# A change to a kernel

A Trainium2 kernel in raw Bass. Each change is traced through the code before it is run; then its result is given, and at the end why.

## The inputs

From the reference program:

~~~python
kernel_name = 'mk_gnn_resnorm_d4_gnn_r8_0df0b2'
~~~

The reference program's inputs, by name, type and shape:

~~~text
x: float32 [12500, 48]
src: int32 [400000]
dst: int32 [400000]
edge_attr_32: float32 [400000, 32]
edge_attr_40: float32 [400000, 40]
edge_weight: float32 [400000]
node_type_119: int32 [12500]
node_vec: float32 [12500]
L0_gnn_W1: float32 [128, 128]
L0_gnn_b1: float32 [128]
L0_gnn_W2: float32 [128, 48]
L0_gnn_b2: float32 [48]
L1_gnn_W: float32 [48, 48]
L1_gnn_b: float32 [48]
L2_gnn_W: float32 [48, 48]
L2_gnn_b: float32 [48]
L3_gnn_W1: float32 [48, 40]
L3_gnn_b1: float32 [48]
L3_gnn_W2: float32 [48, 48]
L3_gnn_b2: float32 [48]
L3_gnn_emb: float32 [119, 32]
L3_gnn_adaptW: float32 [32, 32]
L3_gnn_gamma: float32 [48]
L3_gnn_beta: float32 [48]
~~~

## The kernel

This version passes the check below. Parts that the changes do not touch are left out, as marked.

~~~python
import concourse.bass as bass
from concourse import mybir
from concourse.alu_op_type import AluOpType as ALU
from contextlib import ExitStack
import math
F32, BF16, F16, I32, I16 = mybir.dt.float32, mybir.dt.bfloat16, mybir.dt.float16, mybir.dt.int32, mybir.dt.int16
ACT = mybir.ActivationFunctionType
AX = mybir.AxisListType.X
ds = bass.ds
P = 128
CT = 5
NCH = 5
GT = CT * NCH
WN = 32
SPLIT = 3
WK = SPLIT * WN
WD = 6
SC = 3
ST = SC * CT
DT = GT - ST
GE = GT * P
CE = CT * P
F = 48
H0 = 128
EA, EB = 32, 40
NTYPE, G = 119, 32
BW = H0 + G
YW = F + G
F2 = 2 * F
LOW = 4096.0
BUILT = 5
MW = F + 1
CUTOFF = 6.0
LN_EPS = 1e-5
# ... lines 35 to 50 stand in the diff
        self.NT = e // P
        self.NG = e // GE
        assert self.NG * GE == e and self.NG <= P
        self.NB = -(-n // P)
        self.NP = self.NB * P
        self.NR = self.NP // WN
        assert self.NR <= ROUND_BIT
        assert sum(GROUPS) == self.NG
        self.begin = [sum(GROUPS[:q]) for q in range(PARTS)]
        self.TAIL = -(-(GROUPS[-1] * GT + self.NB) // RT)
        self.steps = GROUPS[1:] + (self.TAIL,)
        self.step0 = [sum(self.steps[:q]) for q in range(PARTS)]
        assert all(n * GT + self.NB <= k * RT for n, k in zip(GROUPS, self.steps))
        self.NS = sum(self.steps)
        self.ZT = -(-self.NS * RT // self.NG)
        self.TT = self.ZT * self.NG
        assert DT + 3 <= LINE
        assert P * self.TT < 1 << 24 and max(self.steps) <= P
        self.HB = self.NB // 2
        assert self.NB % 2 == 0 and self.HB * WD <= BANK and DT * WD <= P
        self.ND = -(-self.NP // WD)
        self.CB = max(k for k in range(1, 8) if self.NB % k == 0)
        self.NC = self.NB // self.CB
def links(eng, sem, base=0):
    count = [0]
    def link(ins):
        count[0] += 1
        ins.then_inc(sem, 1)
        eng.wait_ge(sem, base + count[0])
    return link
def bc(ap, shape):
    return ap.to_broadcast(shape)
def gnn(nc, a, out):
    pl = Plan(*a["size"])
    N, E, NT, NG, NB, NP = pl.N, pl.E, pl.NT, pl.NG, pl.NB, pl.NP
    def dram(name, shape, dt=F32):
        return nc.dram_tensor(name, shape, dt, kind="Internal").ap()
    d = dict(
# ... lines 89 to 98 left out
        htab=dram("htab", [NP, SPLIT, MW], BF16),
        gates=dram("gates", [P, NT, F]),
        hist=dram("hist", [P, PARTS, CT * NB]),
        order=dram("order", [P * pl.TT, OW]),
        blocks=dram("blocks", [pl.NS, len(RB) + 1, LINE], I32),
    )
    ctx = ExitStack()
    with ctx:
# ... lines 107 to 120 left out
            mult=sb("mult", [P, NB]),
# ... lines 122 to 125 left out
        assert 2 * NB * MW <= NP
# ... lines 127 to 164 left out
def prologue(nc, pl, a, d, r, ps):
    NT, NG, E, NB = pl.NT, pl.NG, pl.E, pl.NB
# ... lines 167 to 172 left out
    with Stage(nc, "pro") as s:
# ... lines 174 to 236 left out
        def _(dve):
# ... lines 238 to 258 left out
            link(v.tensor_tensor(hi[:, :], hi[:, :], lo[:, :], ALU.subtract))
# ... lines 260 to 264 left out
            link(v.tensor_scalar(rnd[:, 1:2], rnd[:, 0:1], float(-WN), float(pl.NP), ALU.mult, ALU.add))
# ... lines 266 to 277 left out
            link(v.tensor_tensor(rowf[:, 2, :], rowf[:, 1, :], rowf[:, 0, :], ALU.subtract))
# ... lines 279 to 282 left out
            for c in range(4, NC):
                types(c)
                if c == 4:
# ... lines 286 to 288 left out
                    link(v.tensor_tensor(thi[:, :], thi[:, :], tlo[:, :], ALU.subtract))
                if c == 5:
                    link(v.tensor_reduce(tlim[:, 0:1], thi[:, :], AX, ALU.max))
                    link(v.tensor_scalar(tcount[:, 0:1], tlim[:, 0:1], float(2 ** 10 // WD + 1), None, ALU.mult))
                    link(v.tensor_copy(out1[:, DT:DT + 1], tcount[:, 0:1]))
                    link(v.tensor_scalar(out1[:, DT:DT + 1], out1[:, DT:DT + 1], 10, None, ALU.arith_shift_right))
                if c == 6:
                    link(v.tensor_copy(tcount[:, 0:1], out1[:, DT:DT + 1]))
                    link(v.tensor_scalar(tcount[:, 0:1], tcount[:, 0:1], 1.0, float(pl.ND), ALU.add, ALU.min))
                    link(v.tensor_tensor(tcount[:, 0:1], tcount[:, 0:1], rnd[:, 0:1], ALU.max))
                    link(v.tensor_scalar(tlim[:, 0:1], tcount[:, 0:1], float(-WD), float(pl.ND * WD), ALU.mult, ALU.add))
# ... lines 300 to 323 left out
        def _(act):
# ... lines 325 to 338 left out
            for c in range(NC):
                k = c % 2
                rows = slice(c * CN, (c + 1) * CN)
# ... lines 342 to 377 left out
def chunk_cols(c):
    return slice(c * CT, (c + 1) * CT)
def chunk_edges(c):
    return slice(c * CE, (c + 1) * CE)
def pass0(nc, pl, a, d, r, ps):
    NG, NB, NT = pl.NG, pl.NB, pl.NT
# ... lines 384 to 390 left out
    with Stage(nc, "l0") as s:
# ... lines 392 to 479 left out
        def _(dve):
# ... lines 481 to 492 left out
            def one_hot(g, c):
                v.tensor_tensor(lhs[0:WN, chunk_edges(c)], bc(nid[:, c:c + 1], [WN, CE]), dstb[:, ds((g % 2) * GE + c * CE, CE)], ALU.is_equal).then_inc(oht_ready, 1)
# ... lines 495 to 502 left out
            for part in range(PARTS):
              with dve.Fori(pl.begin[part], pl.begin[part] + GROUPS[part]) as g:
# ... lines 505 to 514 left out
                v.tensor_tensor(drel[:, :].rearrange("p (c t) -> p c t", t=CT), dcolf[:, :].rearrange("p (c t) -> p c t", t=CT),
                                bc(base.rearrange("p o c -> p c o"), [P, NCH, CT]), ALU.subtract).then_inc(self_rel, 1)
                v.tensor_copy(slof[:, :], slo[:, :]).then_inc(self_sd, 1)
                v.tensor_copy(shif[:, :], shi[:, :]).then_inc(self_sd, 1)
                def source_digits(c):
                    v.tensor_tensor(hlo[:, c, :, :], bc(count_row[:, None, :], [P, CT, P]),
                                    bc(slof[:, chunk_cols(c)].rearrange("p (t o) -> p t o", o=1), [P, CT, P]), ALU.is_equal)
                    v.tensor_tensor(hhi[:, c, :, :], bc(count_row[:, None, 0:NB], [P, CT, NB]),
                                    bc(shif[:, chunk_cols(c)].rearrange("p (t o) -> p t o", o=1), [P, CT, NB]), ALU.is_equal).then_inc(hs_ready, 1)
                def by_edge(steps, i):
                    dve.wait_ge(self_rel, steps)
                    dve.wait_ge(ohe_ready, i * 2 + 1)
                    v.tensor_tensor(ohe[:, :, :], bc(count_row[:, None, 0:WN], [P, GT, WN]),
                                    bc(drel[:, :].rearrange("p (t o) -> p t o", o=1), [P, GT, WN]), ALU.is_equal).then_inc(ohe_ready, 1)
                    dve.wait_ge(ohe_ready, i * 2 + 2)
                    v.tensor_copy(oheb[:, :, :, :].rearrange("p c t n -> p (c t) n"), ohe[:, :, :]).then_inc(ohe_ready, 1)
                with dve.Fori(0, rounds) as k:
# ... lines 532 to 545 left out
                    v.tensor_scalar(nid[:, :], nid[:, :], float(WN), None, ALU.add).then_inc(self_nid, 1)
# ... lines 547 to 558 left out
                with dve.Fori(0, rounds) as k:
                    w = before + k
                    v.tensor_tensor(drel[:, :], drel[:, :], bc(count_row[:, WN:WN + 1], [P, GT]), ALU.subtract).then_inc(self_rel, 1)
# ... lines 562 to 570 left out
              dve.wait_ge(hist_out, (part + 1) * 16)
              add = links(dve, self_hist, part * CT)
              v.tensor_copy(hist[:, :], hsrc).then_inc(hist_copied, 1)
              dve.wait_ge(hist_copied, part + 1)
# ... lines 575 to 578 left out
        def _(pe):
# ... lines 580 to 584 left out
            for part in range(PARTS):
              with pe.Fori(pl.begin[part], pl.begin[part] + GROUPS[part]) as g:
# ... lines 587 to 617 left out
                pe.wait_ge(hist_free, part + 1)
# ... lines 619 to 625 left out
        def _(act):
# ... lines 627 to 632 left out
            for part in range(PARTS):
              with act.Fori(pl.begin[part], pl.begin[part] + GROUPS[part]) as g:
# ... lines 635 to 643 left out
              act.wait_ge(hist_copied, part + 1)
              act.nop(nofuse=True)
              act.dma_start(d["hist"][:, part, :], hist[:, :]).then_inc(hist_out, 16)
            act.wait_ge(hist_out, (PARTS + 1) * 16)
# ... lines 648 to 653 left out
def per_block(column, count):
    return bc(column.rearrange("p (b o) -> p b o", o=1), [P, count, F])
def epilogue0(nc, pl, a, d, r, ps):
# ... lines 657 to 660 left out
    with Stage(nc, "e0") as s:
# ... lines 662 to 714 left out
        def _(pool):
# ... lines 716 to 718 left out
            def add_bias(c):
                b, k = runs[c]
                g.tensor_tensor(bias[:, c % 2, 0:k, :], bc(b2[:, None, :], [P, k, F]), per_block(r["indeg"][:, b:b + k], k), ALU.mult).then_inc(self_bias, 1)
# ... lines 722 to 730 left out
            for c in range(n + 1):
                if c < n:
                    scale_rows(c)
                if c:
# ... lines 735 to 738 left out
                    g.tensor_tensor(rest[:, (c - 1) % 2, 0:k, :], y[:, b:b + k, :], r["yhm"][:, b:b + k, 0:F], ALU.subtract).then_inc(rest_made, 1)
        @block.scalar
        def _(act):
# ... lines 742 to 744 left out
            for c in range(n + 5):
# ... lines 746 to 755 left out
                if c < n:
                    b, k = runs[c]
                    nc.scalar.activation(acc[0:F2, b * P:(b + k) * P], bc(none[0:F2, :], [F2, k * P]), ACT.Copy).then_inc(cleared, 1)
# ... lines 759 to 770 left out
        def _(dve):
# ... lines 772 to 788 left out
            link(v.tensor_tensor(rowf[:, 2, :], rowf[:, 1, :], rowf[:, 0, :], ALU.subtract))
# ... lines 790 to 803 left out
                b, k = runs[c]
                dve.wait_ge(sq_ready, c + 1)
                v.tensor_reduce(squares[:, b:b + k], sq[:, c % 2, 0:k, :], AX, ALU.add).then_inc(var_ready, 1)
            def scale(c):
                b, k = runs[c]
                xs = x[:, b:b + k, :]
                dve.wait_ge(std_ready, c + 1)
                v.reciprocal(rstd[:, b:b + k], std[:, b:b + k]).then_inc(self_v, 1)
                dve.wait_ge(self_v, c + 1)
                v.tensor_tensor(xs, xs, per_block(rstd[:, b:b + k], k), ALU.mult).then_inc(normed, 1)
            for c in range(n + 2):
                if c < n:
                    centre(c)
                if 1 <= c <= n:
                    variance(c - 1)
                if c >= 2:
                    scale(c - 2)
def load_bodies(eng, who, pl, r, g, starts=()):
    if f"{who}_bodies" not in r["regs"]:
        r["regs"][f"{who}_bodies"] = [eng.alloc_register(f"{who}_bodies{i}") for i in range(3)]
    regs = r["regs"][f"{who}_bodies"]
    eng.load(list(starts) + regs, r["meta1"][0:1, ds(g, 1), DT - len(starts):DT + 3])
    most = pl.NG * pl.ND
    if f"{who}_counts" not in r["kept"]:
        r["kept"][f"{who}_counts"] = [eng.alloc_register(f"{who}_counts{i}") for i in range(2)]
    counts = r["kept"][f"{who}_counts"]
    for count, reg in zip(counts, regs[1:]):
        eng.reg_alu(count, reg, 2 ** most.bit_length() - 1, ALU.bitwise_and)
    limits = [(1, pl.ND), (0, most), (0, most)]
    return [eng.snap(reg, min_val=lo, max_val=hi) for reg, (lo, hi) in zip([regs[0]] + counts, limits)]
def pass1(nc, pl, a, d, r, ps):
# ... lines 835 to 841 stand in the diff
    count_row = ps[:, 2 * BANK:2 * BANK + P]
    packed = ps[0:F2, 3 * BANK:3 * BANK + DT * WD]
    pair = [ps[:, (4 + 2 * k) * BANK:(6 + 2 * k) * BANK].rearrange("p (h x) -> p h x", x=BANK)[:, :, 0:HB * WD] for k in range(2)]
    turned = [ps[0:F, (6 + k) * BANK:(7 + k) * BANK] for k in range(2)]
    PB = BANK // NB
    totals = [ps[:, (4 + q // PB) * BANK + q % PB * NB:(4 + q // PB) * BANK + (q % PB + 1) * NB] for q in range(PARTS)]
    acc = r["acc"]
    LB = 4
    batches = [(b, min(LB, NB - b)) for b in range(0, NB, LB)]
    with Stage(nc, "l1") as s:
        ids = s.sb("ids", [P, 2, GT, 2], I32)
        sd = s.sb("sd", [P, 2, ST, 2], I32)
        rows = s.sb("rows", [P, 2, ST, F])
        ohe = s.sb("ohe", [P, ST, WN])
        nodes = s.sb("nodes", [P, GT])
        digits = s.sb("digits", [P, 2, GT], I32)
        far = s.sb("far", [P, ST + GT])
        near = s.sb("near", [P, DT])
        hi6 = s.sb("hi6", [P, DT])
        lo_d = s.sb("lo_d", [P, DT])
        base4 = s.sb("base4", [P, NG, SC])
        inside = s.sb("inside", [P, DT])
        key = s.sb("key", [P, 2, DT])
        iota_key = s.sb("iota_key", [P, NB * WD], F16)
        hlo = s.sb("hlo", [P, BUILT, P], BF16)
        okey = s.sb("okey", [P, BUILT, NB * WD], BF16)
        adj = s.sb("adj", [P, NB, DT * WD], F16)
        hot = s.sb("hot", [P, NCH, CT, NB], BF16)
        prod = s.sb("prod", [P, NCH, CT, NB])
        rank = s.sb("rank", [P, GT])
# ... lines 872 to 879 left out
        tile_no = s.sb("tile_no", [P, RT])
        first_tile = s.sb("first_tile", [P, PARTS, NB])
        last_tile = s.sb("last_tile", [P, PARTS, NB])
        hist = s.sb("hist", [P, PARTS, CT * NB])
        begun = s.sb("begun", [MOST, PARTS, NB])
        block_no = s.sb("block_no", [MOST, PARTS, RT])
        blk = s.sb("blk", [MOST, PARTS, len(RB) + 1, LINE], I32)
        first_of = s.sb("first_of", [MOST, PARTS * len(RB)])
# ... lines 888 to 890 left out
        tiles = s.sb("tiles", [P, PARTS, NB], I32)
# ... lines 892 to 900 left out
        blk_ready, blk_out = s.sem("blk_ready"), s.sem("blk_out")
        first_found, blk_made = s.sem("first_found"), s.sem("blk_made")
# ... lines 903 to 906 left out
        def _(sp):
# ... lines 908 to 918 left out
            sp.wait_ge(blk_ready, RT + 1)
            for q, (step0, steps) in enumerate(zip(pl.step0, pl.steps)):
                sp.dma_start(d["blocks"][step0:step0 + steps, :, :], blk[0:steps, q, :, :]).then_inc(blk_out, 16)
            sp.wait_ge(blk_out, PARTS * 16)
# ... lines 923 to 945 left out
        def _(pool):
# ... lines 947 to 956 left out
            assert NG % 2 == 1
# ... lines 958 to 963 left out
        def _(dve):
# ... lines 965 to 978 left out
            prep(v.memset(blk[:, :, :, :], 0))
            prep(v.tensor_scalar(tile_p[:, :], r["iota_p"][:, :], float(RT), None, ALU.mult))
            prep(v.tensor_scalar(tile_no[:, :], r["iota_row"][:, 0:RT], tile_p[:, :], None, ALU.add))
            prep(v.tensor_scalar(base4[:, :, :], r["basef"][:, 0:NG, 0:SC], 4.0, None, ALU.mult))
            prep(v.tensor_scalar(r["dbase"][:, :, :], r["dbase"][:, :, :], 16.0, None, ALU.mult))
            for k in range(0, NB * WD, P):
                wide = min(P, NB * WD - k)
                prep(v.tensor_scalar(iota_key[:, k:k + wide], r["iota_row"][:, 0:wide], float(k + 1), None, ALU.add))
            done = 5 + -(-NB * WD // P)
            dve.wait_ge(totals_ready, 1)
            for q in range(PARTS):
                v.tensor_scalar(tiles[:, q, :], totals[q], float(P - 1), None, ALU.add).then_inc(self_prep, 1)
            dve.wait_ge(self_prep, done + PARTS)
            v.tensor_scalar(tiles[:, :, :], tiles[:, :, :], P.bit_length() - 1, None, ALU.arith_shift_right).then_inc(self_prep, 1)
            dve.wait_ge(self_prep, done + PARTS + 1)
            tilesf = prod[:, 0:2, :, :].rearrange("p c t b -> p (c t) b")[:, 0:PARTS, :]
            v.tensor_scalar(tilesf, tiles[:, :, :], 1.0, None, ALU.max).then_inc(self_prep, 1)
            dve.wait_ge(self_prep, done + PARTS + 2)
            for q in range(PARTS):
                v.tensor_tensor_scan(last_tile[:, q, :], ones[:, 0:NB], tilesf[:, q, :], 0.0, ALU.mult, ALU.add).then_inc(self_prep, 1)
            dve.wait_ge(self_prep, done + 2 * PARTS + 2)
            v.tensor_tensor(first_tile[:, :, :], last_tile[:, :, :], tilesf, ALU.subtract).then_inc(self_prep, 1)
            dve.wait_ge(self_prep, done + 2 * PARTS + 3)
            for q in range(PARTS):
                v.tensor_scalar(last_tile[0:1, q, :], first_tile[0:1, q, :], float(P), float(pl.step0[q] * RT * P), ALU.mult, ALU.add).then_inc(first_set, 1)
            dve.wait_ge(count_set, 1)
            dve.sem_inc(acc_added, 1)
            dve.wait_ge(none_set, 1)
            for q, (b, k) in enumerate(batches):
                if q >= 2:
                    dve.wait_ge(lone_turned, q - 1)
                v.tensor_tensor(lone[:, q % 2, 0:k, :], r["x"][:, b:b + k, :], per_block(has_none[:, b:b + k], k), ALU.mult).then_inc(lone_made, 1)
            starts = [dve.alloc_register(f"dense{t}") for t in range(DT)]
            places = [dve.alloc_register(f"place_d{t}") for t in range(DT)]
            spots = [dve.alloc_register(f"place_s{c}") for c in range(SC)]
            step, left, over = (dve.alloc_register(f"window_{k}") for k in ("step", "left", "over"))
            for reg in places + spots:
                dve.reg_mov(reg, 0)
            def add_sums(w):
                dve.wait_ge(acc_ready, w + 1)
                at = [dve.snap(reg, min_val=0, max_val=pl.NP - WN) for reg in spots] + [dve.snap(reg, min_val=0, max_val=pl.ND * WD - WD) for reg in places]
                for i in range(ADDS):
                    dve.wait_ge(acc_added, w * ADDS + i + 1)
# ... lines 1022 to 1028 stand in the diff
                v.tensor_copy(nodes[:, :], mine[:, :, 1]).then_inc(self_id, 1)
                v.tensor_scalar(digits[:, 0, :], mine[:, :, 0], P - 1, None, ALU.bitwise_and).then_inc(self_id, 1)
                v.tensor_scalar(digits[:, 1, :], mine[:, :, 0], P.bit_length() - 1, None, ALU.arith_shift_right).then_inc(self_id, 1)
                dve.wait_ge(self_id, g * 9 + 3)
                dve.sem_inc(ids_used, 1)
                v.tensor_copy(r["lof"][:, ds(g * GT, GT)], digits[:, 0, :]).then_inc(self_id, 1)
                v.tensor_copy(far[:, ST:ST + GT], digits[:, 1, :]).then_inc(self_id, 1)
                v.tensor_copy(lo_d[:, :], digits[:, 0, ST:GT]).then_inc(self_id, 1)
                v.tensor_scalar(hi6[:, :], digits[:, 1, ST:GT], float(WD), 1.0, ALU.mult, ALU.add).then_inc(self_id, 1)
# ... lines 1038 to 1044 stand in the diff
                starts32, rounds, _before, _last = load_group(dve, "dve", pl, r, g)
                bodies, before, last = load_bodies(dve, "dve", pl, r, g, starts)
                dve.reg_mov(step, 0)
                dve.reg_alu(left, rounds, WN, ALU.mult)
                dve.reg_alu(left, left, -WN, ALU.add)
                dve.wait_ge(self_id, g * 9 + 9)
                dve.nop(nofuse=True)
                with dve.Fori(0, bodies) as k:
                    w = before + k
                    dve.wait_ge(self_shift, w * 2 + 1)
                    v.scalar_tensor_tensor(inside[:, :], near[:, :], float(-16 * (WD - 1)), near[:, :], ALU.add, ALU.mult).then_inc(self_key, 1)
                    v.scalar_tensor_tensor(key[:, 0, :], near[:, :], 1.0 / 16, hi6[:, :], ALU.mult, ALU.add).then_inc(self_key, 1)
                    dve.wait_ge(self_key, w * 3 + 2)
                    v.scalar_tensor_tensor(key[:, 1, :], inside[:, :], 0.0, key[:, 0, :], ALU.is_le, ALU.mult).then_inc(self_key, 1)
                    dve.wait_ge(self_key, w * 3 + 3)
                    def one_hots(first, end):
                        for t in range(first, end):
                            dve.wait_ge(built, w * DT + t + 1)
                            v.tensor_scalar(hlo[:, t % BUILT, :], r["iota_row_bf"][:, :], lo_d[:, t:t + 1], None, ALU.is_equal)
                            v.tensor_scalar(okey[:, t % BUILT, :], iota_key[:, :], key[:, 1, t:t + 1], None, ALU.is_equal).then_inc(okey_ready, 1)
                    def blocks(c):
                        dve.wait_ge(rank_done, w * NCH + c + 1)
                        v.tensor_tensor(hot[:, c, :, :], bc(count_row[:, None, 0:NB], [P, CT, NB]),
                                        bc(far[:, ST + c * CT:ST + (c + 1) * CT].rearrange("p (t o) -> p t o", o=1), [P, CT, NB]), ALU.is_equal).then_inc(hot_ready, 1)
                    def counts(c):
                        dve.wait_ge(cum_ready, w * NCH + c + 1)
                        v.tensor_tensor(prod[:, c, :, :], cum, hot[:, c, :, :], ALU.mult).then_inc(cum_read, 1)
                    one_hots(0, 4)
                    blocks(0)
                    blocks(1)
                    one_hots(4, 7)
# ... lines 1076 to 1081 left out
                    v.tensor_tensor(ohe[:, :, :], bc(count_row[:, None, 0:4 * WN:4], [P, ST, WN]),
                                    bc(far[:, 0:ST].rearrange("p (t o) -> p t o", o=1), [P, ST, WN]), ALU.is_equal).then_inc(ohe_ready, 1)
                    counts(2)
                    for t in range(DT):
                        dve.reg_alu(places[t], starts[t], 0, ALU.add)
                        dve.reg_alu(starts[t], starts[t], WD, ALU.add)
                    for c in range(SC):
                        dve.reg_alu(spots[c], starts32[c], step, ALU.add)
                    dve.reg_alu(step, step, WN, ALU.add)
                    dve.reg_alu(over, step, -1, ALU.mult)
                    dve.reg_alu(over, over, left, ALU.add)
                    dve.reg_alu(over, over, 31, ALU.arith_shift_right)
                    dve.reg_alu(over, over, WN, ALU.bitwise_and)
                    dve.reg_alu(over, over, -1, ALU.mult)
                    dve.reg_alu(step, step, over, ALU.add)
                    blocks(4)
                    counts(3)
                    counts(4)
                    v.tensor_scalar(far[:, :], far[:, :], float(-4 * WN), None, ALU.add).then_inc(self_shift, 1)
                    v.tensor_scalar(near[:, :], near[:, :], float(-16 * WD), None, ALU.add).then_inc(self_shift, 1)
                    dve.wait_ge(cum_read, (w + 1) * NCH + 1)
                    done = v.tensor_reduce(rank[:, :], prod[:, :, :, :].rearrange("p c t b -> p (c t) b"), AX, ALU.add).then_inc(self_rank, 1)
                    dve.wait_ge(self_rank, w * 7 + 1)
                    v.tensor_copy(ranki[:, :], rank[:, :]).then_inc(self_rank, 1)
                    dve.wait_ge(self_rank, w * 7 + 2)
                    v.tensor_scalar(place[:, 0, :], ranki[:, :], P - 1, None, ALU.bitwise_and).then_inc(self_rank, 1)
                    v.tensor_scalar(place[:, 1, :], ranki[:, :], P.bit_length() - 1, None, ALU.arith_shift_right).then_inc(self_rank, 1)
                    dve.wait_ge(self_rank, w * 7 + 4)
                    v.tensor_copy(placef[:, :, :], place[:, :, :]).then_inc(self_rank, 1)
                    dve.wait_ge(self_rank, w * 7 + 5)
                    v.scalar_tensor_tensor(rowf[:, :], placef[:, 0, :], float(TT), placef[:, 1, :], ALU.mult, ALU.add).then_inc(self_rank, 1)
                    dve.wait_ge(self_rank, w * 7 + 6)
                    dve.nop(nofuse=True)
                    v.tensor_tensor(r["uidx"][:, ds(g * GT, GT)], rowf[:, :], r["uidx"][:, ds(g * GT, GT)], ALU.add).then_inc(self_rank, 1)
# ... lines 1116 to 1135 stand in the diff
        @block.tensor
        def _(pe):
            t_ = nc.tensor
            pe.sem_inc(row_free, SC)
            pe.sem_inc(group_done, 2)
            pe.sem_inc(rank_done, NCH)
            pe.sem_inc(built, BUILT)
            pe.sem_inc(packed_ready, 1)
            pe.sem_inc(acc_ready, 1)
            pe.wait_ge(ones_set, 1)
            pe.wait_ge(hist_in, 16)
            for q in range(PARTS):
                for j in range(CT):
                    done = t_.matmul(totals[q], ones[:, :], hist[:, q, j * NB:(j + 1) * NB], start=(j == 0), stop=(j == CT - 1))
            done.then_inc(totals_ready, 1)
            for q, (b, k) in enumerate(batches):
                pe.wait_ge(lone_made, q + 1)
                if q >= 2:
                    pe.wait_ge(lone_set, q - 1)
                for j in range(k):
                    done = t_.transpose(turned[q % 2][:, j * P:(j + 1) * P], lone[:, q % 2, j, :], r["ident"][:, :])
                done.then_inc(lone_turned, 1)
            pe.wait_ge(ones_set, 2)
            pe.wait_ge(lone_set, len(batches))
            pe.wait_ge(first_set, PARTS)
            def group(g, slot):
                bodies, before, _last = load_bodies(pe, "pe", pl, r, g)
                with pe.Fori(0, bodies) as k:
                    w = before + k
                    def build(first, end):
# ... lines 1166 to 1215 left out
            for part in range(PARTS):
                with pe.Fori(pl.begin[part], pl.begin[part] + 1) as g:
# ... lines 1218 to 1220 left out
                    t_.matmul(cum, ones[0:1, :], bc(last_tile[0:1, part:part + 1, :], [1, CT, NB]), start=True, stop=False, skip_group_check=True)
                    for j in range(1, CT):
                        t_.matmul(cumf[:, j * NB:CT * NB], ones[:, :], hist[:, part, 0:(CT - j) * NB], start=False, stop=False, skip_group_check=True)
                begin, slot = pl.begin[part], pl.begin[part] % 2
                with pe.Fori(0, GROUPS[part] // 2) as h:
                    group(begin + 2 * h, slot)
                    group(begin + 2 * h + 1, 1 - slot)
                if GROUPS[part] % 2:
                    with pe.Fori(begin + GROUPS[part] - 1, begin + GROUPS[part]) as g:
                        group(g, slot)
def epilogue1(nc, pl, a, d, r, ps):
# ... lines 1232 to 1235 left out
    with Stage(nc, "e1") as s:
        wt = s.sb("wt", [F2, F])
        part = s.sb("part", [F2, 1])
# ... lines 1239 to 1282 left out
        def _(pool):
            g = nc.gpsimd
            pool.wait_ge(p_high, 1)
            g.tensor_tensor(pt[:, :, :], pt[:, :, :], parts[:, :, 0, F:YW], ALU.subtract).then_inc(p_rest, 1)
            def take_high(c):
                b, k = runs[c]
                pool.wait_ge(high_made, c + 1)
                g.tensor_tensor(y[:, b:b + k, :], y[:, b:b + k, :], parts[:, b:b + k, 0, 0:F], ALU.subtract).then_inc(rest_made, 1)
            def take_mid(c):
                b, k = runs[c]
                pool.wait_ge(mid_made, c + 1)
                if c == 0:
                    pool.wait_ge(p_mid, 1)
                    g.tensor_tensor(parts[:, :, 2, F:YW], pt[:, :, :], parts[:, :, 1, F:YW], ALU.subtract).then_inc(p_rest, 1)
                    pool.wait_ge(p_rest, 2)
                g.tensor_tensor(parts[:, b:b + k, 2, 0:F], y[:, b:b + k, :], parts[:, b:b + k, 1, 0:F], ALU.subtract).then_inc(y_ready, 1)
# ... lines 1299 to 1337 left out
        def _(dve):
# ... lines 1339 to 1341 left out
            v.tensor_scalar(part[:, :], r["iota_p"][0:F2, :], float(F), None, ALU.is_lt).then_inc(w_set, 1)
            dve.wait_ge(w_set, 1)
            v.tensor_scalar(part[:, :], part[:, :], 1.0 - 1.0 / LOW, 1.0 / LOW, ALU.mult, ALU.add).then_inc(w_set, 1)
            dve.wait_ge(w_set, 2)
            dve.wait_ge(w_in, 48)
            v.tensor_scalar(wt[:, :], wt[:, :], part[:, :], None, ALU.mult).then_inc(w_set, 1)
# ... lines 1348 to 1350 left out
            def centre(c):
# ... lines 1352 to 1356 left out
                v.tensor_tensor(us, us, bc(b1[:, None, :], [P, k, F]), ALU.add).then_inc(shifted, 1)
# ... lines 1358 to 1385 left out
def load_slots(eng, who, r, blk, n, b):
    if who not in r["regs"]:
        r["regs"][who] = [eng.alloc_register(f"{who}{i}") for i in range(TEN)]
    regs = r["regs"][who]
    eng.load(regs, blk[0:1, ds(n % 2, 1), b, 0:TEN])
    return [eng.snap(reg, min_val=0, max_val=(TEN - 1) * MW) for reg in regs]
def scatter_pass(nc, pl, a, d, r, ps, layer):
    NG, NB, NT, TT = pl.NG, pl.NB, pl.NT, pl.TT
    READ0 = GROUPS[0]
# ... lines 1395 to 1397 left out
    pairs, singles, job0 = (GATES3 if gated else GATES2)
    JOBS = pairs + singles
    assert JOBS < READ0 and 2 * GATES2[0] + GATES2[1] == GATES3[2] and job0 + 2 * pairs + singles == (NG if gated else GATES3[2])
    EDGE = 32 if gated else 16
    spans = [(begin, end, many) for begin, end, many in ((0, pairs, 2), (pairs, JOBS, 1)) if end > begin]
# ... lines 1403 to 1409 left out
    LW = MW if gated else YW
    SET = NCH * LW
    look = [ps[:, c * BANK:c * BANK + CT * LW].rearrange("p (t f) -> p t f", f=LW) for c in range(NCH)]
    red = [ps[:, (NCH + k) * BANK:(NCH + k) * BANK + TEN * MW] for k in range(2)]
    count_row = ps[:, 7 * BANK:7 * BANK + P]
    first = [sum(RB[:b]) for b in range(len(RB))]
    WIDE = (NB - 1 + TEN) * MW
    STEP = len(RB)
    agg = r["agg"]
    order = d["order"].rearrange("(p t) f -> p t f", t=TT)
    LAST = len(RB) - 1
    with Stage(nc, f"l{layer}") as s:
# ... lines 1422 to 1429 left out
        ordb = [s.sb(f"ordb{b}", [P, RB[b], OW]) for b in range(len(RB))]
        assert len(set(RB)) == 1 and TEN <= LINE and STEP <= LINE
        blk = s.sb("blk", [1, 2, STEP + 1, LINE], I32)
        none = s.sb("none", [1, TEN * MW], BF16)
        ohs = [s.sb(f"ohs{b}", [P, RB[b], P]) for b in range(len(RB))]
# ... lines 1435 to 1449 left out
        ord_in = [s.sem(f"ord_in{b}") for b in range(len(RB))]
        blk_in = s.sem("blk_in")
        ohs_ready, red_ready, agg_added = s.sem("ohs_ready"), s.sem("red_ready"), s.sem("agg_added")
        if gated:
            gin = s.sb("gin", [P, 2, GT, F])
            gate = s.sb("gate", [P, GT, MW])
# ... lines 1456 to 1478 left out
            cut = s.sb("cut", [P, 2, GT])
# ... lines 1480 to 1482 left out
        def _(sp):
            def load_order(n):
                sp.wait_ge(agg_added, n * STEP + 1)
                sp.wait_ge(blk_in, (n + 1) * 16)
                sp.nop(nofuse=True)
                sp.dma_start(blk[:, ds(n % 2, 1), :, :].rearrange("o q b k -> o (q b k)"), d["blocks"][ds(n, 1), :, :].rearrange("o b k -> o (b k)")).then_inc(blk_in, 16)
                for b in range(len(RB)):
                    sp.wait_ge(red_ready, n * len(RB) + b + 1)
                    sp.nop(nofuse=True)
                    sp.dma_start(ordb[b][:, :, :], order[:, ds(n * RT + first[b], RB[b]), :]).then_inc(ord_in[b], 16)
# ... lines 1493 to 1520 left out
            for begin, end, many in spans:
                with sp.Fori(begin, end) as g:
# ... lines 1523 to 1528 left out
            for part in range(1, PARTS):
                begin = pl.begin[part]
                with sp.Fori(begin, begin + 1) as g:
                    load_edges(g)
                    for c in range(NCH):
                        sp.wait_ge(sc[c], begin * CT * 16)
                    load_order(g - READ0)
                with sp.Fori(begin + 1, begin + GROUPS[part]) as g:
# ... lines 1537 to 1564 left out
        def _(dve):
# ... lines 1566 to 1568 left out
            dve.sem_inc(agg_added, STEP + 1)
# ... lines 1570 to 1578 left out
            for q in range(SPLIT):
                v.tensor_scalar(in_win[q * WN:(q + 1) * WN, :], r["iota_p"][q * WN:(q + 1) * WN, :], float(-q * WN), None, ALU.add)
# ... lines 1581 to 1585 left out
            def block_digits(n, b):
                lo = ordb[b][:, :, MW:OW]
                dve.wait_ge(ord_in[b], (n + 1) * 16)
                v.tensor_tensor(ohs[b][:, :, :], bc(count_row[:, None, :], [P, RB[b], P]), bc(lo, [P, RB[b], P]), ALU.is_equal).then_inc(ohs_ready, 1)
            if "first_block" not in r["regs"]:
                r["regs"]["first_block"] = [dve.alloc_register(f"first_block{b}") for b in range(STEP)]
            begins = r["regs"]["first_block"]
            def block_sums(n, b):
                if b == 0:
                    dve.wait_ge(blk_in, (n + 2) * 16)
                    dve.wait_ge(agg_zero, 2)
                    dve.load(begins, blk[0:1, ds(n % 2, 1), STEP, 0:STEP])
                dve.wait_ge(red_ready, n * STEP + b + 1 + STEP)
                dve.wait_ge(agg_added, n * STEP + b + STEP + 1)
                cols = agg[:, ds(dve.snap(begins[b], min_val=0, max_val=(NB - 1) * MW), TEN * MW)]
                v.tensor_tensor(cols, cols, red[b % 2], ALU.add).then_inc(agg_added, 1)
            def group(g, reading, late, head):
# ... lines 1603 to 1606 left out
                if gated:
                    mine = ds(g * GT, GT)
# ... lines 1609 to 1613 left out
                    v.tensor_tensor(cwa[:, :], cwg[:, :], r["adapt"][:, mine], ALU.mult).then_inc(coef_ready, 1)
                with dve.Fori(0, rounds) as k:
# ... lines 1616 to 1619 left out
                    for c in range(NCH):
                        dve.wait_ge(look_ready, m + c + 1)
                        v.tensor_tensor(oht[:, chunk_edges(c)], bc(nid[:, c:c + 1], [WK, CE]), dstb[:, ds((g % 2) * GE + c * CE, CE)], ALU.is_equal).then_inc(oht_ready, 1)
                    dve.wait_ge(oht_ready, m + NCH)
                    v.tensor_scalar(nid[:, :], nid[:, :], float(WN), None, ALU.add).then_inc(self_nid, 1)
                if gated and not reading:
                    dve.wait_ge(edge_in, (g + 1) * EDGE)
                    dve.wait_ge(coef_ready, g + 1)
                    v.tensor_tensor(gate[:, :, 0:F], gin[:, ds(g % 2, 1), :, :].rearrange("p o t f -> p (o t) f"),
                                    bc(cwg[:, :].rearrange("p (t o) -> p t o", o=1), [P, GT, F]), ALU.mult).then_inc(self_gate, 1)
                    dve.wait_ge(self_gate, g + 1)
                    v.tensor_tensor(gate[:, :, 0:F], gate[:, :, 0:F], bc(cwa[:, :].rearrange("p (t o) -> p t o", o=1), [P, GT, F]), ALU.add).then_inc(gate_ready, NCH)
                def take(c):
                    dve.wait_ge(look_ready, last * NCH + NCH + c + 1)
                    if gated:
                        dve.wait_ge(gate_ready, g * NCH + c + 1)
                        dve.wait_ge(u_ready, g * NCH + c + 1)
                        v.tensor_tensor(msg[:, chunk_cols(c), 0:MW], look[c], gate[:, chunk_cols(c), :], ALU.mult).then_inc(look_taken, 1)
# ... lines 1638 to 1645 left out
                for c in range(NCH):
                    take(c)
                    if reading and not head and c <= LAST:
                        block_digits(n, c)
                        if c == NCH - 1:
                            for b in range(NCH, len(RB)):
# ... lines 1652 to 1661 left out
                elif reading:
                    for b in range(LAST):
                        block_sums(n, b)
            with dve.Fori(0, READ0) as g:
                group(g, False, False, False)
            for part in range(1, PARTS):
                begin = pl.begin[part]
                with dve.Fori(begin, begin + 1) as g:
                    group(g, True, part > 1, True)
                with dve.Fori(begin + 1, begin + GROUPS[part]) as g:
                    group(g, True, True, False)
            with dve.Fori(NG - READ0, pl.NS) as n:
                block_digits(n, 0)
                block_sums(n - 1, LAST)
                for b in range(1, len(RB)):
                    block_digits(n, b)
                    block_sums(n, b - 1)
            block_sums(pl.NS - 1, LAST)
            if not gated:
                dve.wait_ge(logit_made, NG + 1)
        @block.tensor
        def _(pe):
            t = nc.tensor
            pe.sem_inc(look_ready, 5)
            pe.sem_inc(win_used, 2)
            pe.sem_inc(red_ready, len(RB))
            pe.sem_inc(z_ready, 2 * NCH)
            pe.wait_ge(zeros_set, 1)
            def block_reduce(n, b):
                pe.wait_ge(ohs_ready, n * len(RB) + b + 1)
                pe.wait_ge(ord_in[b], (n + 1) * 16)
                pe.wait_ge(blk_in, (n + 2) * 16)
                slots = load_slots(pe, "slot", r, blk, n, b)
                pe.wait_ge(agg_added, n * STEP + b + STEP)
                t.matmul(red[b % 2], none[:, 0:P], none[:, :], start=True, stop=False, skip_group_check=True)
                for k in range(TEN):
                    done = t.matmul(red[b % 2][:, ds(slots[k], MW)], ohs[b][:, k, :],
                                    ordb[b][:, k, 0:MW], start=False, stop=False, skip_group_check=True)
                done.then_inc(red_ready, 1)
            def make_hidden(g, many, i):
                pe.wait_ge(ea_in[i // NCH][i % NCH], (g + 1) * 16)
                pe.wait_ge(sil_ready, item0(g, many) + i + 1)
                t.matmul(zps, w1[:, :], eat[:, i // NCH, i % NCH, :], start=True, stop=True).then_inc(z_ready, 1)
            def make_gates(g, many, i):
                pe.wait_ge(sil_ready, item0(g, many) + i + 2)
                pe.wait_ge(made_copied, item0(g, many) + i + 1)
                for q in range(EV):
                    wide = F * min(2, CT - 2 * q)
                    done = t.matmul(gps[:, 2 * q * F:2 * q * F + wide], sil[:, i % 2, q * P:(q + 1) * P], w2[:, 0:wide], start=True, stop=True)
                done.then_inc(made_ready, 1)
            def jobs(g, many):
                make_hidden(g, many, 0)
                for i in range(many * NCH):
                    if i + 1 < many * NCH:
                        make_hidden(g, many, i + 1)
                    make_gates(g, many, i)
            def look_up(g):
                _starts, rounds, before, last_round = load_group(pe, "pe", pl, r, g)
                with pe.Fori(0, rounds) as k:
                    w = before + k
                    n = w * NCH
                    pe.wait_ge(win_in, (w + 1) * 16 * NCH)
                    for c in range(NCH):
                        pe.wait_ge(oht_ready, n + c + 1)
                        pe.wait_ge(look_zero, g * NCH + c + 1)
                        for j in range(CT):
                            done = t.matmul(look[c][:, j, :], oht[:, c * CE + j * P:c * CE + (j + 1) * P],
# ... lines 1729 to 1735 left out
            for begin, end, many in spans:
                with pe.Fori(begin + 1, end + 1) as g:
                    look_up(g)
                    jobs(g - 1, many)
            assert JOBS + 1 == READ0
            pe.wait_ge(made_copied, (2 * pairs + singles) * NCH + 1)
            with pe.Fori(READ0, NG) as g:
                look_up(g)
                for b in range(len(RB)):
                    block_reduce(g - READ0, b)
            with pe.Fori(NG - READ0, pl.NS) as n:
                for b in range(len(RB)):
                    block_reduce(n, b)
        @block.scalar
        def _(act):
# ... lines 1751 to 1794 left out
            def group(g, head, reading, end, many):
                _starts, _rounds, _before, last = load_group(act, "act", pl, r, g)
                def make_gates(c):
                    for t in range(c * CT, (c + 1) * CT):
                        done = nc.scalar.activation(gate[:, t, 0:F], gin[:, ds(g % 2, 1), t, :].rearrange("p o f -> p (o f)"), ACT.Identity,
                                                    bias=cwa[:, t:t + 1], scale=cwg[:, t:t + 1])
                    done.then_inc(gate_ready, 1)
                def begin(c):
                    if not head:
                        act.wait_ge(sc[c], g * (CT * 16))
                    cols = ds(g * GT + c * CT, CT)
                    if not gated:
                        act.wait_ge(look_ready, last * NCH + NCH + c + 1)
                        nc.scalar.activation(msg[:, chunk_cols(c), 0:F], look[c][:, :, 0:F], ACT.Copy)
                    nc.scalar.activation(msg[:, chunk_cols(c), MW:OW], r["lof"][:, cols].rearrange("p (t o) -> p t o", o=1), ACT.Copy)
                    nc.scalar.activation(uring[:, chunk_cols(c)], r["uidx"][:, cols], ACT.Copy).then_inc(u_ready, 1)
                def clear_look(c):
                    act.wait_ge(look_taken, g * NCH + c + 1)
                    nc.scalar.activation(look[c], bc(zero[:, :].rearrange("p (t f) -> p t f", f=1), [P, CT, LW]), ACT.Copy).then_inc(look_zero, 1)
                if gated and reading:
                    act.wait_ge(edge_in, (g + 1) * EDGE)
                    act.wait_ge(coef_ready, g + 1)
                    for c in range(NCH):
                        make_gates(c)
                begin(0)
                some_jobs(g - 1, many, 0)
                for c in range(1, NCH):
                    begin(c)
                    clear_look(c - 1)
                    some_jobs(g - 1, many, c)
                clear_look(NCH - 1)
                if gated and not end:
                    cut_weights(g + 1)
            with act.Fori(0, 1) as g:
                group(g, True, False, False, 0)
            for begin, end in ((0, WIDE // 2), (WIDE // 2, WIDE)):
                nc.scalar.activation(agg[:, begin:end], bc(zero[:, 0:1], [P, end - begin]), ACT.Copy).then_inc(agg_zero, 1)
            for begin, end, many in spans:
                with act.Fori(begin + 1, end + 1) as g:
                    group(g, False, False, False, many)
            with act.Fori(READ0, NG - 1) as g:
                group(g, False, True, False, 0)
            with act.Fori(NG - 1, NG) as g:
                group(g, False, True, True, 0)
# ... lines 1839 to 1841 left out
def epilogue2(nc, pl, a, d, r, ps):
# ... lines 1843 to 1847 left out
    with Stage(nc, "e2") as s:
        wt = s.sb("wt", [F2, F2])
        b1 = s.sb("b1", [P, F])
        sums = r["agg"][:, 0:NB * MW].rearrange("p (b f) -> p b f", f=MW)
# ... lines 1852 to 1855 left out
        ht = s.sb("ht", [P, NB, MW])
        parts = s.sb("parts", [P, NB, SPLIT, MW], BF16)
# ... lines 1858 to 1908 left out
        def _(pool):
# ... lines 1910 to 1913 left out
            for c in range(n + 2):
# ... lines 1915 to 1917 left out
                    g.tensor_tensor(ht[:, b:b + k, 0:F], x[:, b:b + k, :], per_block(r["mult"][:, b:b + k], k), ALU.mult).then_inc(scaled, 1)
                if 1 <= c <= n:
                    b, k = runs[c - 1]
                    pool.wait_ge(high_made, c)
                    g.tensor_tensor(ht[:, b:b + k, :], ht[:, b:b + k, :], parts[:, b:b + k, 0, :], ALU.subtract).then_inc(rest_made, 1)
                if c >= 2:
                    b, k = runs[c - 2]
                    pool.wait_ge(mid_made, c - 1)
                    g.tensor_tensor(parts[:, b:b + k, 2, :], ht[:, b:b + k, :], parts[:, b:b + k, 1, :], ALU.subtract).then_inc(y_ready, 1)
        @block.scalar
        def _(act):
            act.wait_ge(eps_set, 1)
            for c in range(n + 5):
                if c < n:
                    b, k = runs[c]
                    cols = slice(0, k // 2 * P)
# ... lines 1934 to 1956 left out
        def _(dve):
# ... lines 1958 to 1960 left out
            v.tensor_copy(ht[:, :, F:MW], r["mult"][:, :].rearrange("p (b o) -> p b o", o=1)).then_inc(mult_set, 1)
            dve.wait_ge(w_in, 48)
            def centre(c):
# ... lines 1964 to 1968 left out
                v.tensor_tensor(us, us, bc(b1[:, None, :], [P, k, F]), ALU.add).then_inc(shifted, 1)
# ... lines 1970 to 1993 left out
def epilogue3(nc, pl, a, d, r, ps, out):
# ... lines 1995 to 1999 left out
    with Stage(nc, "e3") as s:
        gam = s.sb("gam", [P, F])
        bet = s.sb("bet", [P, F])
        both = r["agg"][:, 0:NB * MW].rearrange("p (b f) -> p b f", f=MW)
# ... lines 2004 to 2035 left out
        def _(pool):
            g = nc.gpsimd
            def shape(c):
# ... lines 2039 to 2041 left out
                g.tensor_tensor(hs, hs, bc(gam[:, None, :], [P, k, F]), ALU.mult).then_inc(self_g, 1)
                pool.wait_ge(self_g, c + 1)
                g.tensor_tensor(hs, hs, bc(bet[:, None, :], [P, k, F]), ALU.add).then_inc(affine, 1)
# ... lines 2045 to 2080 left out
        def _(dve):
            v = nc.vector
            v.memset(eps[:, :], LN_EPS).then_inc(eps_set, 1)
            def centre1(c):
                b, k = runs[c]
                hs, xs = h[:, b:b + k, :], x[:, b:b + k, :]
                v.tensor_scalar(tot[:, b:b + k], both[:, b:b + k, F:MW].rearrange("p b o -> p (b o)"), 1e-8, None, ALU.max).then_inc(totals, 1)
# ... lines 2088 to 2163 left out
        mult=np.pad(i["node_vec"], (0, pad)).reshape(-1, P).T,
# ... lines 2165 to 2179 left out
~~~

## The check

Each version is built for the chip and then run in the instruction-level simulator with its race detector on. The run must end, and the outputs must be finite and agree with the reference within bounds. A version can fail by a data race, a semaphore race, a deadlock, NaN or inf, wrong values, a read of memory that it has not written, or a refusal by the build. The simulator fills memory that was never written with NaN and refuses most reads of bytes that still belong to an earlier tile.

## Change 1, to the kernel above

~~~diff
--- before.py
+++ after.py
@@ -35,16 +35,16 @@
 BANK = 512
 AHEAD = 3
 ROUND_BIT = 512
-GROUPS = (40, 28, 20, 15, 12, 10)
+GROUPS = (54, 29, 17, 11, 8, 6)
 PARTS = len(GROUPS)
 OW = MW + 1
-RB = (10, 10, 10, 10)
+RB = (10, 10, 10, 10, 10)
 LINE = 16
 RT = sum(RB)
 TEN = RB[0]
 RUN = 10
-GATES2 = (39, 0, 0)
-GATES3 = (8, 31, 78)
+GATES2 = (19, 34, 0)
+GATES3 = (0, 53, 72)
 class Plan:
     def __init__(self, n, e):
         self.N, self.E = n, e
@@ -835,7 +835,7 @@
     NG, NB, TT, HB = pl.NG, pl.NB, pl.TT, pl.HB
     MOST = max(pl.steps)
     ADDS = SC + DT
-    assert GROUPS[0] == RT
+    assert RT <= GROUPS[0]
     hacc = ps[0:F, 0:SC * WN].rearrange("p (c n) -> p c n", n=WN)
     cumf = ps[:, BANK:BANK + CT * NB]
     cum = cumf.rearrange("p (t b) -> p t b", b=NB)
@@ -1022,7 +1022,7 @@
                     cols = acc[0:F, ds(at[i], WN)] if i < SC else acc[0:F2, ds(at[i], WD)]
                     more = hacc[:, i, :] if i < SC else packed[:, (i - SC) * WD:(i - SC + 1) * WD]
                     v.tensor_tensor(cols, cols, more, ALU.add).then_inc(acc_added, 1)
-            def group(g, part):
+            def group(g, numbering):
                 mine = ids[:, ds(g % 2, 1), :, :].rearrange("p o t k -> p (o t) k")
                 dve.wait_ge(ids_in, (g + 1) * 16)
                 dve.nop(nofuse=True)
@@ -1038,7 +1038,7 @@
                 v.scalar_tensor_tensor(near[:, :], nodes[:, ST:GT], 16.0, r["dbase"][:, ds(g, 1), :].rearrange("p o t -> p (o t)"), ALU.mult, ALU.subtract).then_inc(self_id, 1)
                 v.scalar_tensor_tensor(far[:, 0:ST].rearrange("p (c t) -> p c t", t=CT), nodes[:, 0:ST].rearrange("p (c t) -> p c t", t=CT), 4.0,
                                        bc(base4[:, ds(g, 1), :].rearrange("p o c -> p c o"), [P, SC, CT]), ALU.mult, ALU.subtract).then_inc(self_id, 1)
-                if part == 0:
+                if numbering:
                     v.tensor_tensor(begun[:, :, :], first_tile[0:MOST, :, :], bc(tile_no[0:MOST, ds(g, 1)].rearrange("p (q o) -> p q o", o=1), [MOST, PARTS, NB]), ALU.is_le).then_inc(self_blk, 1)
                     dve.wait_ge(self_blk, g + 1)
                     v.tensor_reduce(block_no[:, :, ds(g, 1)].rearrange("p q o -> p (q o)"), begun[:, :, :], AX, ALU.add).then_inc(blk_ready, 1)
@@ -1116,20 +1116,20 @@
                     dve.wait_ge(self_rank, w * 7 + 7)
                 dve.wait_ge(self_shift, last * 2 + 3)
             dve.wait_ge(lone_set, len(batches))
-            for part in range(PARTS):
-                if part == 1:
-                    dve.wait_ge(blk_ready, RT)
-                    tens = block_no[:, :, :].rearrange("p q (b k) -> p (q b) k", k=TEN)
-                    v.tensor_scalar(first_of[:, :], tens[:, :, 0], float(MW), None, ALU.mult).then_inc(first_found, 1)
-                    dve.wait_ge(first_found, 1)
-                    for q in range(PARTS):
-                        mine = slice(q * len(RB), (q + 1) * len(RB))
-                        v.scalar_tensor_tensor(blk[:, q, 0:len(RB), 0:TEN], tens[:, mine, :], float(MW), bc(first_of[:, mine].rearrange("p (b o) -> p b o", o=1), [MOST, len(RB), TEN]), ALU.mult, ALU.subtract)
-                        v.tensor_scalar(blk[:, q, len(RB), 0:len(RB)], first_of[:, mine], float(-MW), None, ALU.add).then_inc(blk_made, 1)
-                    dve.wait_ge(blk_made, PARTS)
-                    dve.sem_inc(blk_ready, 1)
-                with dve.Fori(pl.begin[part], pl.begin[part] + GROUPS[part]) as g:
-                    group(g, part)
+            with dve.Fori(0, RT) as g:
+                group(g, True)
+                dve.wait_ge(blk_ready, RT)
+                tens = block_no[:, :, :].rearrange("p q (b k) -> p (q b) k", k=TEN)
+                v.tensor_scalar(first_of[:, :], tens[:, :, 0], float(MW), None, ALU.mult).then_inc(first_found, 1)
+                dve.wait_ge(first_found, 1)
+                for q in range(PARTS):
+                    mine = slice(q * len(RB), (q + 1) * len(RB))
+                    v.scalar_tensor_tensor(blk[:, q, 0:len(RB), 0:TEN], tens[:, mine, :], float(MW), bc(first_of[:, mine].rearrange("p (b o) -> p b o", o=1), [MOST, len(RB), TEN]), ALU.mult, ALU.subtract)
+                    v.tensor_scalar(blk[:, q, len(RB), 0:len(RB)], first_of[:, mine], float(-MW), None, ALU.add).then_inc(blk_made, 1)
+                dve.wait_ge(blk_made, PARTS)
+                dve.sem_inc(blk_ready, 1)
+            with dve.Fori(RT, NG) as g:
+                group(g, False)
             with dve.Fori(NG - 1, NG) as g:
                 _bodies, _before, last = load_bodies(dve, "dve", pl, r, g)
                 add_sums(last + 1)
~~~

### Trace

1. The hunks, in the diff's order.
- Constants: `GROUPS` becomes (54, 29, 17, 11, 8, 6) and `RB` becomes five tens, so `RT` goes from 40 to 50 and `STEP` from 4 to 5. `GATES2` becomes (19, 34, 0) and `GATES3` (0, 53, 72). These touch the `Plan` sizes, `block_no`, `blk`, `first_of`, `tile_no`, `ordb`, `ohs`, and the `red` banks as indexed by `b % 2`.
- The assert in `pass1`: `GROUPS[0] == RT` becomes `RT <= GROUPS[0]`.
- The `group` signature: `part` becomes `numbering`.
- Inside `group`: `if part == 0` becomes `if numbering`, which guards `begun`, `block_no`, `self_blk` and `blk_ready`.
- The driver of the DVE stream in `pass1`: the Python loop over parts with one `Fori` each becomes `dve.Fori(0, RT)` followed by `dve.Fori(RT, NG)`. The block holding `first_of`, `blk`, `first_found`, `blk_made` and `sem_inc(blk_ready, 1)` moves.

2. Do the constants still satisfy the printed asserts? `sum(GROUPS)` is 54+29+17+11+8+6 = 125. The old sum is 40+28+20+15+12+10 = 125, so `NG` is unchanged and odd, as `assert NG % 2 == 1` asks. For `n * GT + self.NB <= k * RT`, the pairs give 1350+NB <= 1450, 725+NB <= 850, 425+NB <= 550, 275+NB <= 400 and 200+NB <= 300, so NB <= 100 is needed. The old pair 700+NB <= 800 already needed that. The last pair holds through the ceiling in `TAIL`. These close.

3. Gate counts. In the ungated layer, `JOBS` = 19+34 = 53 < 54, and 2*19+34 = 72 equals `GATES3[2]`. `job0 + 2*pairs + singles` is 0+72 = 72. In the gated layer, `JOBS` = 0+53 = 53 and 72+0+53 = 125 = NG. `assert JOBS + 1 == READ0` gives 54 == 54. `spans` drops the empty pair span through `if end > begin`. The asserts close.

4. Small shapes. `max(pl.steps)` is 29 against 28 (the tail is at most ceil(250/50) = 5), so `MOST` is 29. `TEN <= LINE` is 10 <= 16 and `STEP <= LINE` is 5 <= 16. `tile_no` has 50 columns, and `ds(g, 1)` with g below 50 stays inside. `first_of` has 6*5 = 30 columns, which matches `tens` with 6*50/10 = 30 rows. These accesses are in bounds. In the scatter stages one more `ordb` (10*50*4 = 2000 bytes) and one more `ohs` (10*128*4 = 5120 bytes) cost 7120 bytes per partition. The total cannot be formed, because many allocations are left out.

5. The new driver in `pass1`. The lines are:
`with dve.Fori(0, RT) as g:`
`group(g, True)`
`dve.wait_ge(blk_ready, RT)`
The wait has the same indentation as `group(g, True)`, so it is in the loop body and executes on every trip. It does not execute once after the fiftieth trip. What is `blk_ready` on the first trip?

6. Increments of `blk_ready`. Inside `group`, under `if numbering`, `v.tensor_reduce(block_no[:, :, ds(g, 1)]..., AX, ALU.add).then_inc(blk_ready, 1)` gives one per trip. After the wait, `dve.sem_inc(blk_ready, 1)` gives one more. Both are in the DVE stream.
- Trip g=0: `dve.wait_ge(self_blk, g + 1)` asks 1 and is met by the `begun` instruction. The reduce raises `blk_ready` to 1. The rest of `group` runs, then `wait_ge(blk_ready, 50)` finds 1.
- Trips g=1, g=25 and g=49 would supply the other 49 increments, but they follow that wait in the same stream.

7. Could an unseen line pre-charge `blk_ready`? The passing code settles this. The sync engine waits `sp.wait_ge(blk_ready, RT + 1)` before it sends `blk` to `d["blocks"]`. The old DVE stream makes 40 reductions and then one `sem_inc`, which is exactly 41 = RT+1. A pre-charge of 40 or more would release that DMA before `blk` was filled. So the semaphore starts at 0 and counts only these increments. The wait for 50 at value 1 cannot be met.

8. Could another engine free the DVE? The sync engine only waits on `blk_ready`. The tensor engine's `group` depends on DVE products such as `hot_ready` and `okey_ready`, so it stops once the DVE stops. The Trainium skill says engines synchronise only through semaphores, and it names an unsatisfiable semaphore wait as a cause of hangs. The DVE waits for its own later instructions, and this does not depend on timing.

9. The repeated tail, had it been reached. `dve.wait_ge(first_found, 1)` and `dve.wait_ge(blk_made, PARTS)` carry constant thresholds. They would order only the first trip, and `sem_inc` would push `blk_ready` past RT+1 many times. These are consequences of the same placement and lie beyond the stop.

10. The PE side of `pass1` still walks the six parts with `pl.begin[part]` and `GROUPS[part]`, while the DVE walks 0..49 and 50..124. Both cover 125 groups in order, and waits inside `group` use g and w, not the part. No mismatch arises there.

11. The `red` banks with five blocks. `red[b % 2]` gives block b=4 bank index 0, and the next step's b=0 also index 0. `block_reduce` waits `agg_added >= n*STEP + b + STEP`. DVE seeds `agg_added` with STEP+1 = 6. For n=1, b=0 the wait is 10, met after 4 additions, which are blocks 0 to 3 of n=0. By that wait alone, block 4 of n=0 may still be unread in `red[0]` when the clearing matmul with `none` writes it. With four blocks the parity alternated across steps. A second fault therefore appears possible in the scatter passes: PE writing the bank that the VectorE add reads. It is met only after `pass1`.

12. Ranking. The wait for `blk_ready` at 50 on trip g=0 is certain on every schedule and stands in `pass1`, ahead of the scatter layers, whose stages are numbered after `l1`. The `red` reuse is later and is never reached. The space growth of step 4 is the only thing that could be met earlier, at the build, and the printed lines do not show it overflowing. The forecast is a hang: the DVE waits in its first numbering trip for increments that only its later trips make.

Verdict before the run: it deadlocks (chance of passing: 2 in 100).

### Result

The version deadlocked.

~~~text
DeadlockException: Deadlock detected!
simulate(): machine quiescent with 17 timeline(s) still parked — deadlock:
  core 0 I-6170: parked on SemWait { wait: SyncWait { sync_type: semaphore, id: 106, ant_name: Some("l1_ids_used"), wait_mode: sem_ge_reg, wait_value: None, wait_reg: Some("SP_tmp_6167") }, receive_overhead_ns: 0 }
  core 0 I-6306: parked on SemWait { wait: SyncWait { sync_type: semaphore, id: 127, ant_name: Some("l1_built"), wait_mode: sem_ge_reg, wait_value: None, wait_reg: Some("Activation_tmp_6302") }, receive_overhead_ns: 4 }
  core 0 I-6418: parked on SemWait { wait: SyncWait { sync_type: semaphore, id: 107, ant_name: Some("l1_sd_in"), wait_mode: sem_ge_reg, wait_value: None, wait_reg: Some("Pool_tmp_6415") }, receive_overhead_ns: 8 }
  core 0 I-7095: parked on SemWait { wait: SyncWait { sync_type: semaphore, id: 130, ant_name: Some("l1_blk_ready"), wait_mode: sem_ge_imm, wait_value: Some(50), wait_reg: None }, receive_overhead_ns: 7 }
[cut]
~~~

## Trying a fix

Steps 5 to 8 found this: I-7095 waits for `l1_blk_ready` at 50 inside trip 0, which supplies one. The `blk` lines must run once, after `Fori(0, RT)`. Step 11's bank clash comes from odd `STEP`; `block_reduce` must wait one addition more at block 0.

~~~diff
--- before.py
+++ after.py
@@ -1119,14 +1119,14 @@
             with dve.Fori(0, RT) as g:
                 group(g, True)
-                dve.wait_ge(blk_ready, RT)
-                tens = block_no[:, :, :].rearrange("p q (b k) -> p (q b) k", k=TEN)
-                v.tensor_scalar(first_of[:, :], tens[:, :, 0], float(MW), None, ALU.mult).then_inc(first_found, 1)
-                dve.wait_ge(first_found, 1)
-                for q in range(PARTS):
-                    mine = slice(q * len(RB), (q + 1) * len(RB))
-                    v.scalar_tensor_tensor(blk[:, q, 0:len(RB), 0:TEN], tens[:, mine, :], float(MW), bc(first_of[:, mine].rearrange("p (b o) -> p b o", o=1), [MOST, len(RB), TEN]), ALU.mult, ALU.subtract)
-                    v.tensor_scalar(blk[:, q, len(RB), 0:len(RB)], first_of[:, mine], float(-MW), None, ALU.add).then_inc(blk_made, 1)
-                dve.wait_ge(blk_made, PARTS)
-                dve.sem_inc(blk_ready, 1)
+            dve.wait_ge(blk_ready, RT)
+            tens = block_no[:, :, :].rearrange("p q (b k) -> p (q b) k", k=TEN)
+            v.tensor_scalar(first_of[:, :], tens[:, :, 0], float(MW), None, ALU.mult).then_inc(first_found, 1)
+            dve.wait_ge(first_found, 1)
+            for q in range(PARTS):
+                mine = slice(q * len(RB), (q + 1) * len(RB))
+                v.scalar_tensor_tensor(blk[:, q, 0:len(RB), 0:TEN], tens[:, mine, :], float(MW), bc(first_of[:, mine].rearrange("p (b o) -> p b o", o=1), [MOST, len(RB), TEN]), ALU.mult, ALU.subtract)
+                v.tensor_scalar(blk[:, q, len(RB), 0:len(RB)], first_of[:, mine], float(-MW), None, ALU.add).then_inc(blk_made, 1)
+            dve.wait_ge(blk_made, PARTS)
+            dve.sem_inc(blk_ready, 1)
             with dve.Fori(RT, NG) as g:
                 group(g, False)
@@ -1693,5 +1693,5 @@
                 pe.wait_ge(blk_in, (n + 2) * 16)
                 slots = load_slots(pe, "slot", r, blk, n, b)
-                pe.wait_ge(agg_added, n * STEP + b + STEP)
+                pe.wait_ge(agg_added, n * STEP + b + STEP + (STEP % 2 if b == 0 else 0))
                 t.matmul(red[b % 2], none[:, 0:P], none[:, :], start=True, stop=False, skip_group_check=True)
                 for k in range(TEN):
~~~

Fifty trips now supply the 50 increments before the wait, and `sem_inc` makes 51 for the sync engine. At block 0 the tensor engine waits for all `n * STEP` additions; for n=0 the seed of 6 meets it. The last addition of step n-1 needs only its own reduce, so no cycle shows in the printed lines. Remaining risks are left-out `group` lines and left-out counts that assumed four blocks or 40 groups. Chance of passing: 77 in 100.

The patched version passed the check.

The run confirms that the patched version passes, though it was not run on a chip. Moving the block cures the deadlock and keeps all of the change. No run tested the `agg_added` hunk alone, so its need rests on the printed code: in the loop over `n` from `NG - READ0`, `block_digits(n, 0)` stands before `block_sums(n - 1, LAST)`, so `ohs_ready` does not order that last addition before the next reduce. For the same reason the last addition of step n-1 needs more than its own reduce: it also follows `block_digits(n, 0)` and the earlier additions, but none of these waits for the reduce of block 0 of step n. Where it stands inside `group` is left out. At block 0 it gives up the overlap of the previous step's last addition with the next reduce, which an index alternating across steps would keep. No other printed place needs mending.

## Why change 1 failed

The deciding rule comes from the code: a wait cannot be met by increments that come later in its own stream. Before the change the same lines stood under `if part == 1:`, between two hardware loops, so they ran once, after the 40 trips of part 0 with `RT` = 40. A chip would hang too; the Trainium skill's page on debugging hangs lists unsatisfiable waits as a cause.

The trace in hindsight. The forecast was right. Steps 5 and 6 decided it, and they hold where they rest on the wait's place in the loop and the value 1 on trip 0. Step 6 words one point wrongly: the other 49 increments would come from all the trips 1 to 49, not from three of them. Step 7 concludes more than its figure of 40 supports: a pre-charge of 1 would already let the old wait for 41 pass at the fortieth reduction, before `blk` was filled, and this is what puts the start at 0.

Step 4's open space total rested on left-out allocations; the simulator ran this version, so the build accepted it.

Step 11's second fault is in the printed code, but the failing version stopped before it. For n=1, b=0 the patched version raises the wait from 10 to 11, which is all five additions of n=0. With four blocks, `b % 2` alternated across steps and the shorter wait was enough. No run showed this fault.

To carry over. When a once-only block after a counted loop is moved next to a new hardware loop, check its indentation: a wait for the loop's full count inside the body stops on the first trip when only the trips of that loop supply the count. When a block count turns from even to odd, recheck waits that guard a buffer chosen by `b % 2`.
